# A change to a kernel

A Trainium2 kernel in raw Bass. Each change is traced through the code before it is run; then its result is given, and at the end why.

## The inputs

From the reference program:

~~~python
kernel_name = 'mk_decoder_preln_d1_seqx_r8_83f4bb'
~~~

The reference program's inputs, by name, type and shape:

~~~text
x: float32 [64, 64, 128]
ctx_768: float32 [64, 64, 96]
L0_attn_key: float32 [4, 256, 128]
L0_attn_value: float32 [4, 256, 128]
L0_attn_in_proj_weight: float32 [384, 128]
L0_attn_out_proj_weight: float32 [128, 128]
L0_xattn_Wq: float32 [128, 128]
L0_xattn_bq: float32 [128]
L0_xattn_Wk: float32 [96, 128]
L0_xattn_bk: float32 [128]
L0_xattn_Wv: float32 [96, 128]
L0_xattn_bv: float32 [128]
L0_xattn_W1: float32 [128, 256]
L0_xattn_b1: float32 [256]
L0_xattn_W2: float32 [256, 128]
L0_xattn_b2: float32 [128]
L0_ffn_wq: float32 [128, 128]
L0_ffn_wk: float32 [128, 128]
L0_ffn_wv: float32 [128, 128]
L0_ffn_wo: float32 [128, 128]
L0_ffn_w_router: float32 [128, 8]
L0_ffn_wg: float32 [8, 128, 384]
L0_ffn_wu: float32 [8, 128, 384]
L0_ffn_wd: float32 [8, 384, 128]
L0_ffn_g1: float32 [128]
L0_ffn_g2: float32 [128]
~~~

## The kernel

This version passes the check below. Parts that the changes do not touch are left out, as marked.

~~~python
from contextlib import ExitStack
import numpy as np
import concourse.bass as bass
from concourse import mybir
F32 = mybir.dt.float32
BF16 = mybir.dt.bfloat16
I32 = mybir.dt.int32
ALU = mybir.AluOpType
ACT = mybir.ActivationFunctionType
AX = mybir.AxisListType
P = 128
BATCH, SEQ, E, CE = 64, 64, 128, 96
HEADS, D = 16, 8
TOKENS = BATCH * SEQ
TILE, SUB = 512, 4
TILES = TOKENS // TILE
SUBS = TOKENS // P
EXPERTS, HIDDEN = 8, 384
HC = HIDDEN // P
FF = 256
W_GATE, W_UP, W_DOWN = 0, HIDDEN, 2 * HIDDEN
W_ALL = W_DOWN + HC * E
USED = (2 * TOKENS + EXPERTS * (P - 1)) // P
BLOCKS = USED + 1
UNROLL = 8
DUMMIES = USED - 2 * TOKENS // P
REGION = 2 * TOKENS // P
REGION_BITS = 6
assert REGION == 1 << REGION_BITS and REGION > TOKENS // P
TILES_A = 5
FULL = (2 * TILES_A * TILE - EXPERTS * (P - 1) + P - 1) // P
COVERED = (2 * TILES_A * TILE + EXPERTS * (P - 1)) // P
SEGMENTS = 2 * EXPERTS
ROW = E + 2
HELD = 4
SCALE = float(D) ** -0.5
VW = HEADS * (D + 1)
HALF = HEADS // 2
SLOTS = 4
GROUPS = HEADS // SLOTS
ROWS = P // GROUPS
QUARTER = P // 4
BANKS = 4
C_ID, C_ROT, C_LOW, C_COS, C_SIN, C_MASK, C_IOTA, C_BLK = 0, 128, 256, 384, 448, 512, 640, 648
C_ROW = C_BLK + BLOCKS
C_PAD = C_ROW + 2 * SUBS
C_NEXT = C_PAD + EXPERTS + DUMMIES
C_ALL = C_NEXT + SEGMENTS
N_FIRST_LOADS, N_LOADS = 3, 18
MOVED = 2 * SUB * 16
SCALED_FROM = 10
def slot_row(c):
    h, d = divmod(c, D)
    return h // SLOTS * ROWS + d * SLOTS + h % SLOTS
def by_slot(w):
    return w.rearrange("p (g k d) -> p g d k", g=GROUPS, d=D)
def in_slots(w):
    return w.rearrange("p (g d k) -> p g d k", g=GROUPS, d=D)
def constants():
    c = np.zeros((P, C_ALL), np.float32)
    c[:, C_ID:C_ID + P] = np.eye(P)
    half = D // 2
    for o in range(P):
        d = o % D
        if d < half:
            c[slot_row(o + half), C_ROT + slot_row(o)] = -1.0
        else:
            c[slot_row(o - half), C_ROT + slot_row(o)] = 1.0
    c[:, C_LOW:C_LOW + P] = np.triu(np.ones((P, P)), 1)
# ... lines 70 to 72 left out
    c[:, C_COS:C_COS + SEQ] = np.tile(np.repeat(np.cos(emb).T, SLOTS, axis=0), (GROUPS, 1))
    c[:, C_SIN:C_SIN + SEQ] = np.tile(np.repeat(np.sin(emb).T, SLOTS, axis=0), (GROUPS, 1))
# ... lines 75 to 77 left out
    c[:, C_IOTA:C_IOTA + EXPERTS] = np.arange(EXPERTS)
    c[:, C_BLK:C_BLK + BLOCKS] = np.arange(BLOCKS)
    p, sub = np.arange(P)[:, None], np.arange(SUBS)[None, :]
    for k in range(2):
        c[:, C_ROW + k * SUBS:C_ROW + (k + 1) * SUBS] = k * TOKENS + p * SUBS + sub
    c[:, C_NEXT:C_NEXT + SEGMENTS] = REGION
    c[:, C_NEXT + EXPERTS - 1] = REGION - EXPERTS * REGION
    c[:, C_PAD:C_PAD + EXPERTS + DUMMIES] = 2 * TOKENS + P * np.arange(EXPERTS + DUMMIES)[None, :] + p
    return c
SELF, CROSS, ROTARY = range(3)
KINDS = 3
JOBS = sorted(((t, k) for t in range(TILES) for k in range(KINDS)), key=lambda x: 3 * x[0] + 10 * x[1])
N_JOBS = len(JOBS)
TILE_OF, KIND_OF = [t for t, _ in JOBS], [k for _, k in JOBS]
JOB_OF = {x: n for n, x in enumerate(JOBS)}
DISTANCE = 4
assert all(JOB_OF[t, k + 1] - JOB_OF[t, k] >= DISTANCE for t in range(TILES) for k in range(KINDS - 1))
STEPS = {
    2: {SELF: (((), ("st",)), ((), ("ap",)), ((), ("xT",)), ((), ("k",))),
# ... lines 97 to 111 left out
MOVES = ("s0", "s1", "s2", "s3")
CHOICE = ("c0", "c1", "c2")
TABLES_A, TABLES_B = ("ta0", "ta1", "ta2"), ("tb0", "tb1", "tb2", "tb3", "tb4")
NOT_ON_PE = ("st", "ap", "ap3", "st2", "ap2", "pl") + CHOICE + MOVES + TABLES_A + TABLES_B
def steps_at(n, p, place):
    for away in (-3, -2, -1, 1, 2):
        if 0 <= n + away < N_JOBS and not (away == -2 and n == N_JOBS - 1 and p > 0):
            for name in STEPS[away][KIND_OF[n + away]][p][place]:
                yield name, n + away
    if n == N_JOBS - 1 and place == 1 and p < len(TABLES_A):
        yield TABLES_A[p], n
def first_steps():
    for name in ("st", "ap", "xT", "k", "q", "v"):
        yield name, 0
    for name in ("st", "ap", "xT", "k"):
        yield name, 1
LAST = N_JOBS - 1
TAIL_AT = {
# ... lines 130 to 156 left out
def tail_steps(j):
    return TAIL_AT.get(j, ())
# ... lines 159 to 173 left out
X_BANK, TAIL_BANK, Y_BANKS = 0, 1, (2, 3)
class Use:
    def __init__(self, c, bank, turn):
        self.c, self.bank, self.turn = c, bank, turn
    def filled(self):
        return self.c + 1
    def drained(self):
        return self.turn + 1
# ... lines 182 to 184 left out
    def new(key, bank=None):
        bank = len(uses) % BANKS if bank is None else bank
        uses[key] = Use(len(uses), bank, turns[bank])
        turns[bank] += 1
    def steps(items, bank=None):
        for name, n in items:
            if name in ("st", "st2"):
                norms[name, n] = len(norms) + 1
            if name not in NOT_ON_PE:
                new((name, n), bank)
    def exps(n, p):
        for g in range(2):
            new(("tr", n, p, g))
# ... lines 198 to 203 left out
USES, NORMS, TURNS = count_uses()
THIRDS = {m: 0 for m in range(-1, len(NORMS) + 1)}
for (name, n), m in NORMS.items():
    if name == "st" and KIND_OF[n] == ROTARY:
        THIRDS[m] = TILE_OF[n] + 1
def wait(eng, sem, value):
    if value > 0:
        eng.wait_ge(sem, value)
def build(nc, a, out):
    with ExitStack() as ctx:
        _build(nc, ctx, a, out)
def _build(nc, ctx, a, out):
    def sb(name, shape, dt=F32):
        return ctx.enter_context(nc.sbuf_tensor(name, shape, dt))
    def sem(name):
        return ctx.enter_context(nc.semaphore(name))
# ... lines 220 to 255 left out
    hT = sb("hT", [P, TILE])
    qT = [sb(f"qT{r}", [P, TILE]) for r in range(2)]
    kS = [sb(f"kS{r}", [P, TILE]) for r in range(2)]
    room = [sb(f"room{r}", [P, HEADS * TILE]) for r in range(2)]
    xs = [room[0][:, HALF * TILE + t * TILE:HALF * TILE + (t + 1) * TILE].rearrange("p (s e) -> p s e", s=SUB)
          for t in range(TILES)]
    rope = room[1][:, HALF * TILE:(HALF + 4) * TILE].rearrange("p (k t) -> p k t", k=4)
    kbd = [room[r][:, 0:SLOTS * TILE].rearrange("p (h t) -> p h t", h=SLOTS) for r in range(2)]
    vbd = [sb(f"vbd{r}", [P, 2 * SUB * VW]) for r in range(2)]
    shifted = [sb(f"shifted{r}", [P, HEADS, SEQ]) for r in range(2)]
# ... lines 266 to 283 left out
    region_at = sb("region_at", [P, EXPERTS])
    rank = sb("rank", [P, SUB + 1, EXPERTS])
    pad_at = sb("pad_at", [1, EXPERTS], I32)
    counts_i = sb("counts_i", [1, EXPERTS], I32)
    blocks_i = sb("blocks_i", [1, EXPERTS], I32)
    floors = sb("floors", [1, EXPERTS])
    marks = sb("marks", [1, 3, EXPERTS])
    marks_all = marks[:].rearrange("o k e -> o (k e)")
    done_a, covered, total = [marks[:, k, :] for k in range(3)]
    ended = sb("ended", [1, EXPERTS])
    jump = sb("jump", [1, SEGMENTS])
    ends = [sb(f"ends{k}", [1, SEGMENTS]) for k in range(2)]
    expert_at = sb("expert_at", [1, BLOCKS], I32)
    expert_i = sb("expert_i", [1, 2, BLOCKS], I32)
    base_at = sb("base_at", [1, BLOCKS], I32)
    past = sb("past", [1, 2, BLOCKS * EXPERTS + SEGMENTS * EXPERTS])
    past_sum = sb("past_sum", [1, 2, BLOCKS])
    pads = room[0][:, SLOTS * TILE:SLOTS * TILE + (EXPERTS + DUMMIES) * ROW].rearrange("p (k c) -> p k c", c=ROW)
    spare = room[1][:]
    def spare_pair(at, n):
        return [spare[:, at + r * n:at + (r + 1) * n] for r in range(2)]
    xb_at = SLOTS * TILE
    held_at = [xb_at + UNROLL * ROW, 6 * SLOTS * TILE // 2, 6 * SLOTS * TILE // 2 + W_DOWN, UNROLL * P]
    xbT_at = held_at[2] + W_DOWN
    xb = [spare[:, xb_at + r * ROW:xb_at + (r + 1) * ROW] for r in range(UNROLL)]
    yb = [spare[:, r * P:(r + 1) * P] for r in range(UNROLL)]
    xbT = spare_pair(xbT_at, P)
    th, hh = [spare_pair(HALF * TILE + 2 * k * HIDDEN, HIDDEN) for k in range(2)]
    w_held = [spare[:, at:at + W_DOWN] for at in held_at]
    y_both = [spare[:, k * SUBS * E:(k + 1) * SUBS * E].rearrange("p (s e) -> p s e", e=E) for k in range(2)]
    y_pair = [[room[0][:, (2 * b + k) * TILE:(2 * b + k + 1) * TILE].rearrange("p (s e) -> p s e", e=E) for k in range(2)]
              for b in range(2)]
    residual = room[0][:, HALF * TILE:].rearrange("p (s e) -> p s e", e=E)
    moved_dram = nc.dram_tensor("moved_dram", [(EXPERTS * REGION + DUMMIES) * P, ROW], F32).ap()
    y_dram = nc.dram_tensor("y_dram", [2 * TOKENS + (EXPERTS + DUMMIES) * P, E], F32).ap()
    banks = ctx.enter_context(nc.psum_tensor("ps_s", [P, GROUPS, 512], F32))
    ps_s = banks[:, :, 0:SLOTS * SEQ].rearrange("p g (k s) -> p g k s", k=SLOTS)
    ring = [ctx.enter_context(nc.psum_tensor(f"ring{r}", [P, 512], F32)) for r in range(BANKS)]
# ... lines 322 to 331 left out
    setup_drained = sem("setup_drained")
    x_loaded = [sem(f"x_loaded{t}") for t in range(TILES)]
    ctx_loaded = [sem(f"ctx_loaded{r}") for r in range(2)]
    kbd_loaded = [sem(f"kbd_loaded{r}") for r in range(2)]
# ... lines 336 to 365 left out
    y_stored = [sem(f"y_stored{r}") for r in range(UNROLL)]
# ... lines 367 to 370 left out
    PARTS = 8
# ... lines 372 to 375 left out
    def used(*key):
        return USES[key]
    chain = [0]
    def in_turn(dve, ins):
        chain[0] += 1
        ins.then_inc(dve_chain, 1)
        dve.wait_ge(dve_chain, chain[0])
    numbers = const[:, C_IOTA:C_IOTA + EXPERTS].unsqueeze(1).broadcast_to([P, SUB, EXPERTS])
    def per_expert(x):
        return x.unsqueeze(2).broadcast_to([P, SUB, EXPERTS])
# ... lines 386 to 399 left out
    def hot_dve(dve, n):
        V = nc.vector
        in_turn(dve, V.tensor_reduce(first_at[:, 0], keyed[:, 0], AX.X, ALU.min))
        in_turn(dve, V.tensor_tensor(chosen[:, 0], numbers, per_expert(first_at[:, 0]), ALU.is_equal))
        in_turn(dve, V.scalar_tensor_tensor(keyed[:, 1], chosen[:, 0], float(EXPERTS), keyed[:, 1], ALU.mult, ALU.add))
        in_turn(dve, V.tensor_reduce(first_at[:, 1], keyed[:, 1], AX.X, ALU.min))
        in_turn(dve, V.tensor_tensor(chosen[:, 1], numbers, per_expert(first_at[:, 1]), ALU.is_equal))
    def carry_dve(dve, n):
        V, t = nc.vector, TILE_OF[n]
        V.tensor_copy(carried[:, 0, :], region_at[:] if t == 0 else carried[:, SUB, :])
        in_turn(dve, V.tensor_tensor(sel[:], chosen[:, 0], chosen[:, 1], ALU.add))
        for s in range(SUB):
            add = V.tensor_tensor(carried[:, s + 1, :], carried[:, s, :], sel[:, s, :], ALU.add)
            if s < SUB - 1:
                in_turn(dve, add)
            else:
                add.then_inc(sel_ready, 1)
    def place_dve(dve, n):
# ... lines 418 to 424 left out
        V.tensor_copy(pos_i[r][:], pos_f[:])
        rows = const[:, C_ROW:C_ROW + 2 * SUBS].rearrange("p (k s) -> p k s", k=2)[:, :, t * SUB:(t + 1) * SUB]
        V.tensor_copy(moved[r][:].bitcast(I32)[:, :, :, E], rows)
        dve.wait_ge(weight_ready, t + 1)
        in_turn(dve, V.tensor_scalar(wsum[:], w1st[:], 2.0, 2.0, ALU.mult, ALU.add))
        in_turn(dve, V.reciprocal(moved[r][:, 0, :, E + 1], wsum[:]))
        V.tensor_tensor(moved[r][:, 1, :, E + 1], w1st[:], moved[r][:, 0, :, E + 1], ALU.mult).then_inc(rows_known, 1)
    def row_blocks(dve, out, add):
        V = nc.vector
        in_turn(dve, V.tensor_scalar(counts_i[:], rank[0:1, SUB, :], float(add), None, ALU.add))
        in_turn(dve, V.tensor_scalar(blocks_i[:], counts_i[:], 7, None, ALU.logical_shift_right))
        in_turn(dve, V.tensor_copy(out, blocks_i[:]))
        first = const[0:1, C_IOTA:C_IOTA + EXPERTS]
        in_turn(dve, V.scalar_tensor_tensor(out, first, -float(REGION), out, ALU.mult, ALU.add))
    def sums(dve, src, n):
        V, k, b = nc.vector, 1, 0
        while k < n:
            V.tensor_copy(ends[b][:, 0:k], src[:, 0:k])
            in_turn(dve, V.tensor_tensor(ends[b][:, k:n], src[:, k:n], src[:, 0:n - k], ALU.add))
            src, b, k = ends[b], 1 - b, 2 * k
        return src[:, 0:n]
    def passed(dve, at, jumps, j):
        V, n = nc.vector, jumps.shape[1]
        block = const[0:1, C_BLK:C_BLK + j]
        sides = [past[:, k, 0:j * n].rearrange("o (j n) -> o j n", n=n) for k in range(2)]
        def wide(x):
            return x.unsqueeze(1).broadcast_to([1, j, n])
        in_turn(dve, V.tensor_tensor(sides[0], block.unsqueeze(2).broadcast_to([1, j, n]), wide(at), ALU.is_ge))
        in_turn(dve, V.tensor_tensor(sides[1], sides[0], wide(jumps), ALU.mult))
        in_turn(dve, V.reduce_sum(past_sum[:, 0, 0:j], sides[1], AX.X))
        in_turn(dve, V.tensor_tensor(past_sum[:, 1, 0:j], past_sum[:, 0, 0:j], block, ALU.add))
    def table_out(dve, lo, hi):
        V, n = nc.vector, hi - lo
        V.tensor_scalar(base_at[:, lo:hi], past_sum[:, 1, 0:n], float(P), None, ALU.mult)
        in_turn(dve, V.tensor_copy(expert_i[:, 0, 0:n], past_sum[:, 1, 0:n]))
        in_turn(dve, V.tensor_scalar(expert_i[:, 1, 0:n], expert_i[:, 0, 0:n], REGION_BITS, None,
                                     ALU.logical_shift_right))
        V.tensor_scalar(expert_at[:, lo:hi], expert_i[:, 1, 0:n], float(EXPERTS - 1), float(W_ALL),
                        ALU.min, ALU.mult).then_inc(experts_known, 1)
    def table_a_dve(dve, name):
        V = nc.vector
        if name == "ta0":
            row_blocks(dve, floors[:], 0)
            V.tensor_scalar(jump[:, 0:EXPERTS], floors[:], -1.0, float(REGION), ALU.mult, ALU.add)
            sums(dve, floors, EXPERTS)
        elif name == "ta1":
            passed(dve, ends[0][:, 0:EXPERTS], jump[:, 0:EXPERTS], FULL)
            table_out(dve, 0, FULL)
        else:
            in_turn(dve, V.tensor_scalar(ended[:], ends[0][:, 0:EXPERTS], float(FULL), None, ALU.min))
            V.tensor_copy(done_a[:, 0:1], ended[:, 0:1])
            V.tensor_tensor(done_a[:, 1:], ended[:, 1:], ended[:, 0:EXPERTS - 1], ALU.subtract)
            row_blocks(dve, covered, P - 1)
    def table_b_dve(dve, name):
        V, n = nc.vector, USED - FULL
        if name == "tb0":
            V.tensor_copy(pad_at[:], rank[0:1, SUB, :]).then_inc(pads_known, 1)
            row_blocks(dve, total, P - 1)
        elif name == "tb1":
            last = marks_all[:, 3 * EXPERTS - 1:3 * EXPERTS]
            in_turn(dve, V.tensor_tensor(jump[:], marks_all[:, 1:1 + SEGMENTS], marks_all[:, EXPERTS:], ALU.subtract))
            in_turn(dve, V.tensor_scalar(jump[:, SEGMENTS - 1:], last, -1.0, None, ALU.mult))
            in_turn(dve, V.tensor_tensor(jump[:], jump[:], const[0:1, C_NEXT:C_NEXT + SEGMENTS], ALU.add))
            in_turn(dve, V.tensor_tensor(past[:, 0, 0:SEGMENTS], marks_all[:, EXPERTS:], marks_all[:, 0:SEGMENTS],
                                         ALU.subtract))
        elif name == "tb2":
            sums(dve, past[:, 0, 0:SEGMENTS], SEGMENTS)
        elif name == "tb3":
            passed(dve, ends[1][:], jump[:], n)
        else:
            in_turn(dve, V.tensor_tensor(past_sum[:, 1, 0:n], past_sum[:, 1, 0:n],
                                         done_a[:, 0:1].broadcast_to([1, n]), ALU.add))
            table_out(dve, FULL, USED)
    def blocks(step):
        for j in range(USED):
            step(*divmod(j, UNROLL))
    def later(eng, sem_, value):
        if value > 0:
            eng.wait_ge(sem_, value)
    def there(i, c):
        return 0 <= i * UNROLL + c < USED
    g_bank = [banks[:, r, 0:HIDDEN] for r in range(2)]
    u_bank = [banks[:, 2 + r, 0:HIDDEN] for r in range(2)]
    x_bank = ring[X_BANK][:, 0:P]
    y_bank = [ring[b][:, 0:E] for b in Y_BANKS]
    first_load = COVERED + UNROLL - 2
    LOAD_AT = {first_load + 3 * t: t for t in range(TILES_A)}
    ADD_AT = {first_load + 3 * t + 2 + k: (t, k) for t in range(TILES_A) for k in range(2)}
    STORE_AT = {first_load + 3 * t + 5: t for t in range(TILES_A)}
    def y_at(t):
        if t < TILES_A:
            return y_pair[t % 2]
        sl = slice(t * SUB, (t + 1) * SUB)
        return [y_both[k][:, sl, :] for k in range(2)]
    def add_y(dve, t, k):
        V, y, sl = nc.vector, y_at(t), slice(t * SUB, (t + 1) * SUB)
        if k == 0:
            dve.wait_ge(base_ready, t + 1)
            dve.wait_ge(y_loaded[t], 32)
            V.tensor_tensor(y[0], y[0], residual[:, sl, :], ALU.add).then_inc(first_added, 1)
        else:
            dve.wait_ge(first_added, t + 1)
            V.tensor_tensor(residual[:, sl, :], y[0], y[1], ALU.add).then_inc(summed, 1)
    def load_y(eng, t):
        if 2 <= t < TILES_A:
            eng.wait_ge(summed, t - 1)
        for k in range(2):
            y_k = y_dram[k * TOKENS:(k + 1) * TOKENS].rearrange("(p s) e -> p s e", p=P)
            eng.dma_start(y_at(t)[k], y_k[:, t * SUB:(t + 1) * SUB, :]).then_inc(y_loaded[t], 16)
    def store_out(eng, t):
        eng.wait_ge(summed, t + 1)
        eng.dma_start(out_t[t], residual[:, t * SUB:(t + 1) * SUB, :]).then_inc(stored, 16)
    def experts_sp(sp):
        def store_pads():
            sp.wait_ge(pads_known, 1)
            for e in range(EXPERTS):
                at = sp.value_load(pad_at[0:1, e:e + 1], min_val=0, max_val=(EXPERTS * REGION - 1) * P)
                sp.dma_start(moved_dram[bass.ds(at, P), :], pads[:, e, :]).then_inc(pads_stored, 16)
        sp.wait_ge(experts_known, 1)
        for r in range(2):
            sp.wait_ge(rows_moved[r], MOVED * ((TILES_A + 1 - r) // 2))
        for j in range(USED):
            r = j % UNROLL
            if j == FULL:
                store_pads()
                sp.wait_ge(experts_known, 2)
                for k in range(2):
                    sp.wait_ge(rows_moved[k], MOVED * TILES // 2)
                sp.wait_ge(pads_stored, 16 * (EXPERTS + DUMMIES))
            if j >= UNROLL:
                sp.wait_ge(y_stored[r], 16 * (j // UNROLL))
            at = sp.value_load(base_at[0:1, j:j + 1], min_val=0, max_val=(EXPERTS * REGION + DUMMIES - 1) * P)
            sp.dma_start(xb[r], moved_dram[bass.ds(at, P), :]).then_inc(xb_loaded[r], 16)
        for r in range(UNROLL):
            sp.wait_ge(y_stored[r], 16 * ((USED - r + UNROLL - 1) // UNROLL))
        for t in range(TILES_A, TILES):
            load_y(sp, t)
        for t in range(TILES):
            if t not in [STORE_AT[j] for j in STORE_AT if j < USED]:
                store_out(sp, t)
        sp.wait_ge(stored, 16 * TILES)
    def experts_pool(pool, steps):
        G = nc.gpsimd
        steps(tail_steps(-1))
        for j in range(USED):
            r = j % UNROLL
            pool.wait_ge(y_copied, j + 1)
            G.indirect_dma_start(out=y_dram, in_=yb[r], in_offset=None,
                                 out_offset=bass.IndirectOffsetOnAxis(ap=xb[r].bitcast(I32)[:, E:E + 1], axis=0))\
             .then_inc(y_stored[r], 16)
            steps(tail_steps(j))
    def experts_pe(pe, steps):
# ... lines 577 to 579 left out
        def expert(i, c):
            j = i * UNROLL + c
            at = expert_at[0:1, j:j + 1]
            if j == FULL:
                pe.wait_ge(experts_known, 2)
            return pe.value_load(at, min_val=0, max_val=(EXPERTS - 1) * W_ALL)
        def weights(at, column, n):
            span = (EXPERTS - 1) * W_ALL + n
            return w_exp[:].rearrange("p x c -> p (x c)")[:, column:column + span][:, bass.ds(at, n)]
        def rows_T(i, c):
            r = c % UNROLL
            pe.wait_ge(xb_loaded[r], (i + c // UNROLL) * 16 + 16)
            later(pe, xbT_copied, i * UNROLL + c)
            nc.tensor.transpose(x_bank, xb[r][:, 0:E], ident).then_inc(xbT_filled, 1)
        def gate_up(i, c):
            j, r = i * UNROLL + c, c % 2
            pe.wait_ge(xbT_copied, j + 1)
            pe.wait_ge(w_copied, j + 1)
            later(pe, h_ready, j - 1)
            for bank, column in ((g_bank, W_GATE), (u_bank, W_UP)):
                for k in range(HC):
                    w = w_held[c % HELD][:, column + k * P:column + (k + 1) * P]
                    last = mm(bank[r][:, k * P:(k + 1) * P], w, xbT[r], start=True, stop=True)
            last.then_inc(gu_filled, 1)
        def down(i, c, e):
            j, r = i * UNROLL + c, c % 2
            pe.wait_ge(h_ready, j + 1)
            later(pe, y_copied, j - 1)
            for k in range(HC):
                last = mm(y_bank[r], hh[r][:, k * P:(k + 1) * P], weights(e, W_DOWN + k * E, E),
                          start=(k == 0), stop=(k == HC - 1))
            last.then_inc(y_filled, 1)
# ... lines 612 to 617 left out
        def step(i, c):
            e = expert(i, c)
            if there(i, c + 3):
                rows_T(i, c + 3)
            if there(i, c + 2):
                gate_up(i, c + 2)
            down(i, c, e)
            steps(tail_steps(i * UNROLL + c))
        blocks(step)
    def experts_act(act, steps):
        def hold_weights(i, c):
            j = i * UNROLL + c
            at = expert_at[0:1, j:j + 1]
            if j == FULL:
                act.wait_ge(experts_known, 2)
            e = act.value_load(at, min_val=0, max_val=(EXPERTS - 1) * W_ALL)
            span = (EXPERTS - 1) * W_ALL + W_DOWN
            w = w_exp[:].rearrange("p x c -> p (x c)")[:, 0:span][:, bass.ds(e, W_DOWN)]
            later(act, gu_filled, j - HELD + 1)
            nc.scalar.activation(w_held[c % HELD], w, ACT.Copy).then_inc(w_copied, 1)
        def rows_out(i, c):
            j = i * UNROLL + c
            act.wait_ge(xbT_filled, j + 1)
            later(act, gu_filled, j - 1)
            nc.scalar.activation(xbT[c % 2], x_bank, ACT.Copy).then_inc(xbT_copied, 1)
        def tanh(i, c):
            j, r = i * UNROLL + c, c % 2
            act.wait_ge(gu_filled, j + 1)
            later(act, h_ready, j - 1)
            nc.scalar.activation(th[r], g_bank[r], ACT.Tanh, scale=0.5).then_inc(tanh_ready, 1)
# ... lines 648 to 657 left out
        def step(i, c):
            if there(i, c + 3):
                rows_out(i, c + 3)
                hold_weights(i, c + 3)
            if there(i, c + 2):
                tanh(i, c + 2)
            j = i * UNROLL + c
            if j in LOAD_AT:
                for r in range(UNROLL):
                    act.wait_ge(y_stored[r], 16 * ((COVERED - r + UNROLL - 1) // UNROLL))
                load_y(act, LOAD_AT[j])
            if j in STORE_AT:
                store_out(act, STORE_AT[j])
            steps(tail_steps(i * UNROLL + c))
        blocks(step)
    def experts_dve(dve, steps):
        V = nc.vector
        def gate(i, c):
            j, r = i * UNROLL + c, c % 2
            dve.wait_ge(tanh_ready, j + 1)
            V.scalar_tensor_tensor(th[r], th[r], 1.0, g_bank[r], ALU.add, ALU.mult).then_inc(gated, 1)
            later(dve, y_filled, j - 1)
            dve.wait_ge(gated, j + 1)
            V.tensor_tensor(hh[r], th[r], u_bank[r], ALU.mult).then_inc(h_ready, 1)
        def copy_y(i, c):
            r = c % UNROLL
            dve.wait_ge(y_filled, i * UNROLL + c + 1)
            later(dve, y_stored[r], (i + c // UNROLL) * 16)
            V.tensor_scalar(yb[r], y_bank[c % 2], xb[r][:, E + 1:E + 2], None, ALU.mult).then_inc(y_copied, 1)
        gate(0, 0)
        gate(0, 1)
        steps(tail_steps(-1))
        def step(i, c):
            if there(i, c + 2):
                gate(i, c + 2)
            copy_y(i, c)
            if i * UNROLL + c in ADD_AT:
                add_y(dve, *ADD_AT[i * UNROLL + c])
            steps(tail_steps(i * UNROLL + c))
        blocks(step)
    def combine_dve(dve):
        for t in range(TILES_A, TILES):
            for k in range(2):
                add_y(dve, t, k)
    block = ctx.enter_context(nc.Block())
    x_t = a["x"].rearrange("b q e -> (b q) e").rearrange("(t s p) e -> t p s e", s=SUB, p=P)
    c_t = a["ctx_768"].rearrange("b q e -> (b q) e").rearrange("(t s p) e -> t p s e", s=SUB, p=P)
    out_t = out.rearrange("b q e -> (b q) e").rearrange("(t s p) e -> t p s e", s=SUB, p=P)
    def column(name, lo=0):
        return a[name][lo:lo + P].rearrange("(p o) -> p o", o=1)
    def nothing(n, p):
        pass
    @block.sync
    def _(sp):
        def load_x(t):
            sp.dma_start(xs[t], x_t[t]).then_inc(x_loaded[t], 16)
        def load_ctx(t):
            if t >= 2:
                sp.wait_ge(ring_filled, used("cT", JOB_OF[t - 2, CROSS]).filled())
            sp.dma_start(cin[t % 2][:], c_t[t]).then_inc(ctx_loaded[t % 2], 16)
        first = [(w_given[:, 0:3, :], a["L0_attn_in_proj_weight"].rearrange("(k p) e -> p k e", p=P)),
                 (const[:], a["const"]), (w_given[:, 3, :], a["L0_attn_out_proj_weight"])]
        assert len(first) == N_FIRST_LOADS
        load_x(0)
        for dst, src in first:
# ... lines 723 to 751 left out
        def store_dummies():
            sp.wait_ge(pads_ready, 1)
            for k in range(DUMMIES):
                rows = (EXPERTS * REGION + k) * P
                sp.dma_start(moved_dram[rows:rows + P, :], pads[:, EXPERTS + k, :]).then_inc(pads_stored, 16)
        def load_experts():
            sp.dma_start(w_exp[:, :, W_GATE:W_UP], a["L0_ffn_wg"].rearrange("x p h -> p x h"))\
              .then_inc(experts_loaded, 16)
            sp.dma_start(w_exp[:, :, W_UP:W_DOWN], a["L0_ffn_wu"].rearrange("x p h -> p x h"))\
              .then_inc(experts_loaded, 16)
            for k in range(HC):
                sp.dma_start(w_exp[:, :, W_DOWN + k * E:W_DOWN + (k + 1) * E],
                             a["L0_ffn_wd"][:, k * P:(k + 1) * P, :].rearrange("x p e -> p x e"))\
                  .then_inc(experts_loaded, 16)
# ... lines 766 to 783 left out
    def _(pe):
        mm = nc.tensor.matmul
        setup = banks[:, 2, :].rearrange("p (k c) -> p k c", c=P)
        def setup_first():
            pe.wait_ge(first_loaded, 16 * N_FIRST_LOADS)
            for k in range(4):
                last = nc.tensor.transpose(setup[:, k, :], w_given[:, k, :], ident)
            last.then_inc(setup_filled, 1)
            pe.wait_ge(setup_drained, 1)
        def setup_rotated():
# ... lines 794 to 804 left out
            pe.wait_ge(setup_drained, 3)
        def transposes(ps_g, src, rows=P):
            for s in range(SUB):
                last = nc.tensor.transpose(ps_g[0:rows, s * P:(s + 1) * P], src[:, s, :], ident)
            return last
        def values(ps_g, src, w):
            halves = w.rearrange("p (k q d) -> p q k d", q=2, d=D)
            for b in range(2 * SUB):
                for q in range(2):
                    o = ps_g[SEQ * q:SEQ * q + SEQ, b * SEQ:(b + 1) * SEQ].rearrange("p (k d) -> p k d", d=D)
                    last = mm(o, src[:, b * SEQ:(b + 1) * SEQ], halves[:, q], start=True, stop=True)
            return last
        def drained(u):
            pe.wait_ge(ring_drained[u.bank], u.drained())
        def free(u):
            wait(pe, ring_drained[u.bank], u.drained() - 1)
        def use(name, n):
# ... lines 822 to 841 left out
            elif name == "rk":
                pe.wait_ge(sel_ready, t + 1)
                pe.wait_ge(pool_const, 2)
            else:
                drained(used("cT" if kind == CROSS and name != "q" else "xT", n))
            free(u)
            if name == "xT":
# ... lines 849 to 855 left out
            elif name == "wo":
                w = w_a[:, 3, :] if kind == SELF else w_f[:, 5, :]
                for s in range(SUB):
                    last = mm(ps_g[:, s * P:(s + 1) * P], oT[:, s * P:(s + 1) * P], w, start=True, stop=True)
# ... lines 860 to 869 left out
                    last = mm(ps_g[:, s * EXPERTS:(s + 1) * EXPERTS], hT[:, s * P:(s + 1) * P], w_r[:],
                              start=True, stop=True)
            elif name == "rk":
                rank = ps_g[:, 0:SUB * EXPERTS].rearrange("p (s e) -> p s e", s=SUB)
                mm(rank, const[:, C_LOW:C_LOW + P], sel[:], start=True, stop=False)
                last = mm(rank, ones[:], carried[:, 0:SUB, :], start=False, stop=True)
                if t in (TILES_A - 1, TILES - 1):
                    last = mm(ps_g[:, SUB * EXPERTS:(SUB + 1) * EXPERTS], ones[:], carried[:, SUB, :],
                              start=True, stop=True)
            elif name == "v":
                src, w = {SELF: (xT, w_a[:, 2, :]), CROSS: (cT, w_x[0:CE, 2, :]), ROTARY: (xT, w_f[:, 2, :])}[kind]
                last = values(ps_g, src, w)
            else:
                w = {(SELF, "q"): w_a[:, 0, :], (SELF, "k"): w_a[:, 1, :], (CROSS, "q"): w_xqk[:, 0, :],
                     (CROSS, "k"): w_xqk[0:CE, 1, :], (ROTARY, "q"): w_f[:, 0, :], (ROTARY, "k"): w_f[:, 1, :],
                     (ROTARY, "qr"): w_f[:, 3, :], (ROTARY, "kr"): w_f[:, 4, :]}[kind, name]
                last = mm(ps_g[:], w, (cT if kind == CROSS and name == "k" else xT)[:], start=True, stop=True)
            last.then_inc(ring_filled, 1)
        def scores(n, p):
# ... lines 889 to 891 left out
            if causal:
                for quarter in range(4):
                    out_rows = slice(QUARTER * quarter, QUARTER * quarter + QUARTER)
                    for g in range(GROUPS):
                        some = slice(QUARTER * g, QUARTER * g + QUARTER)
                        mm(ps_s[out_rows, g], identb[some, some],
                           maskb[some, quarter % 2].unsqueeze(1).broadcast_to([QUARTER, SLOTS, SEQ]),
                           start=True, stop=False)
            if p == 0:
                pe.wait_ge(kbd_loaded[r], 16 * SLOTS * (n // 2 + 1))
                if KIND_OF[n] == ROTARY:
                    pe.wait_ge(q_rotated, TILE_OF[n] + 1)
                else:
                    drained(used("q", n))
            for b in range(2):
                tok = (2 * p + b) * SEQ
                for g in range(GROUPS):
                    some = slice(ROWS * g, ROWS * g + ROWS)
                    last = mm(ps_s[SEQ * b:SEQ * b + SEQ, g], qT[r][some, tok:tok + SEQ], kbd[r][some, :, tok:tok + SEQ],
                              start=not causal, stop=True)
            last.then_inc(scores_ready, 1)
        def transpose_scores(n, p):
            pe.wait_ge(centered, n * SUB + p + 1)
            flat = shifted[p % 2][:].rearrange("p h k -> p (h k)")
            for g in range(2):
                u = used("tr", n, p, g)
                free(u)
                for k in range(4):
                    c = (4 * g + k) * P
                    last = nc.tensor.transpose(ring[u.bank][:, k * P:(k + 1) * P], flat[:, c:c + P], ident)
                last.then_inc(ring_filled, 1)
# ... lines 923 to 937 left out
        def steps(items):
            for name, n in items:
                use(name, n)
# ... lines 941 to 950 left out
    def _(act):
# ... lines 952 to 966 left out
        def apply(n):
            m, t, kind = NORMS["st", n], TILE_OF[n], KIND_OF[n]
            act.wait_ge(factors_ready, m)
            r = m % 2
            for s in range(SUB):
                bias = shift[r][:, 1 if kind == ROTARY else 0, s:s + 1]
                scale = (rboth if kind == ROTARY else rstd)[r][:, s:s + 1]
                last = nc.scalar.activation(xh[:, s, :], xs[t][:, s, :], ACT.Identity, bias=bias, scale=scale)
            last.then_inc(normed, 1)
        def apply_third(n):
            m, t = NORMS["st", n], TILE_OF[n]
            r = m % 2
            for s in range(SUB):
                last = nc.scalar.activation(fres[t % 4][:, s, :], xs[t][:, s, :], ACT.Identity,
                                            bias=shift[r][:, 0, s:s + 1], scale=rstd[r][:, s:s + 1])
            last.then_inc(third_rows, 1)
        def apply_rms(n):
            m, t = NORMS["st2", n], TILE_OF[n]
            act.wait_ge(factors_ready, m)
            wait(act, rows_moved[t % 2], MOVED * (t // 2))
            for s in range(SUB):
                last = nc.scalar.activation(hn[t % 2][:, s, :], hres[:, s, :], ACT.Copy, scale=rstd[m % 2][:, s:s + 1])
            last.then_inc(normed, 1)
        def values_out(u, n):
            act.wait_ge(ring_filled, u.filled())
            v = vbd[n % 2][:].rearrange("p (k c) -> p k c", c=2 * (D + 1))
            ps = ring[u.bank][:].rearrange("p (k c) -> p k c", c=D)
            for q in range(2):
                rows = slice(SEQ * q, SEQ * q + SEQ)
                last = nc.scalar.activation(v[rows, :, q * (D + 1):q * (D + 1) + D], ps[rows], ACT.Copy)
            last.then_inc(ring_drained[u.bank], 1)
        def use(name, n):
# ... lines 999 to 1005 left out
            elif name in ("lg", "rk"):
# ... lines 1007 to 1009 left out
                    wait(act, sel_ready, t)
                    act.wait_ge(ring_filled, u.filled())
                    nc.scalar.activation(logits[:], ps[:, 0:SUB, :], ACT.Copy).then_inc(ring_drained[u.bank], 1)
                else:
                    wait(act, rows_known, t)
                    act.wait_ge(ring_filled, u.filled())
                    rows = SUB + 1 if t in (TILES_A - 1, TILES - 1) else SUB
                    nc.scalar.activation(rank[:, 0:rows, :], ps[:, 0:rows, :], ACT.Copy)\
                      .then_inc(ring_drained[u.bank], 1)
                    act.wait_ge(gap_ready, t + 1)
                    nc.scalar.activation(w1st[:], gap[:], ACT.Exp).then_inc(weight_ready, 1)
            if name in MOVES + CHOICE + TABLES_A + TABLES_B or name in ("pl", "st", "ap", "ap3", "st2", "ap2", "wo", "ff", "lg", "rk", "qr", "kr") or (kind == ROTARY and name in ("q", "k")):
                return
            u = used(name, n)
            if name == "v":
                values_out(u, n)
                return
            if name == "k":
                wait(act, kbd_loaded[r], 16 * SLOTS * (n // 2))
# ... lines 1029 to 1043 left out
            elif name == "q":
                ins = (nc.scalar.activation(qT[r][:], ps_g[:], ACT.Identity, bias=bias_qk[:, 0:1]) if kind == CROSS
                       else nc.scalar.activation(qT[r][:], ps_g[:], ACT.Copy))
            elif name == "k":
                ins = (nc.scalar.activation(kS[r][:], ps_g[:], ACT.Identity, bias=bias_qk[:, 1:2]) if kind == CROSS
                       else nc.scalar.activation(kS[r][:], ps_g[:], ACT.Copy))
            ins.then_inc(ring_drained[u.bank], 1)
        def steps(items):
            for name, n in items:
                use(name, n)
# ... lines 1054 to 1078 left out
    def _(dve):
        V = nc.vector
        def shift_scores(n, p):
            pair = n * SUB + p
            dve.wait_ge(scores_ready, pair + 1)
            V.reduce_max(rmax[p % 2][:].rearrange("p (g k) -> p g k", g=GROUPS), ps_s, AX.X).then_inc(rmax_ready, 1)
            if pair >= 2:
                dve.wait_ge(ring_filled, used("tr", *divmod(pair - 2, SUB), 1).filled())
            dve.wait_ge(rmax_ready, pair + 1)
            V.tensor_tensor(shifted[p % 2][:].rearrange("p (g k) s -> p g k s", g=GROUPS), ps_s,
                            rmax[p % 2][:].rearrange("p (g k) -> p g k", g=GROUPS).unsqueeze(3)
                            .broadcast_to([P, GROUPS, SLOTS, SEQ]), ALU.subtract)\
             .then_inc(centered, 1)
        def normalise(n, p):
            r, u = n % 2, used("att", n, p)
            dve.wait_ge(ring_filled, u.filled())
            o = ring[u.bank][:, 0:VW].rearrange("p (h c) -> p h c", h=HEADS)
            V.reciprocal(rden[p % 2][:], o[:, :, D]).then_inc(rden_ready, 1)
            dve.wait_ge(rden_ready, n * SUB + p + 1)
            V.tensor_tensor(att[r][:, p, :].rearrange("p (h d) -> p h d", h=HEADS), o[:, :, 0:D],
                            rden[p % 2][:].unsqueeze(2).broadcast_to([P, HEADS, D]), ALU.mult)\
             .then_inc(ring_drained[u.bank], 1)
        def stats_of(m, src):
            wait(dve, mv_ready, m - 1)
            for s in range(SUB):
                last = V.bn_stats(stats[:, s, :], src[:, s, :])
            last.then_inc(stats_ready, 1)
            wait(dve, factors_ready, m - 2)
            dve.wait_ge(stats_ready, m)
            for s in range(SUB):
                last = V.bn_aggr(mv[m % 2][:, s, :], stats[:, s, :])
            last.then_inc(mv_ready, 1)
        def table(c):
            return const[:, c:c + SEQ].unsqueeze(1).broadcast_to([P, 2 * SUB, SEQ])
        def by_seq(ap):
            return ap.rearrange("p (b q) -> p b q", q=SEQ)
# ... lines 1115 to 1162 left out
        def steps(items):
            for name, n in items:
                use(name, n)
# ... lines 1166 to 1192 left out
    def _(pool):
        G = nc.gpsimd
# ... lines 1195 to 1201 left out
        def step(out_, x, y, op, last=None):
            wait(pool, pool_step, count[0])
            ins = G.tensor_tensor(out_, x, y, op)
            ins.then_inc(pool_step, 1)
            count[0] = count[0] + 1
            if last is not None:
                pool.wait_ge(pool_step, count[0])
                pool.sem_inc(last, 1)
# ... lines 1210 to 1227 left out
        def rms(m):
            r = m % 2
            var, mean = mv[r][:, :, 1], mv[r][:, :, 0]
            pool.wait_ge(mv_ready, m)
            wait(pool, normed, m - 2)
            wait(pool, third_rows, THIRDS[m - 2])
            step(pt[:, 0, :], mean, mean, ALU.mult)
            step(pt[:, 1, :], pt[:, 0, :], var, ALU.add)
            step(pt[:, 2, :], pt[:, 1, :], eps6, ALU.add)
            step(rstd[r][:], pt[:, 2, :], neg_half, ALU.pow, factors_ready)
# ... lines 1238 to 1268 left out
        def steps(items):
            for name, n in items:
                use(name, n)
# ... lines 1272 to 1294 left out
INPUTS = ["x", "ctx_768", "L0_attn_in_proj_weight", "L0_attn_out_proj_weight",
# ... lines 1296 to 1299 left out
def kernel(**inputs):
# ... lines 1301 to 1307 left out
    args = {n[3:]: nc.dram_tensor(n, v.shape, _mybir.dt.from_np(v.dtype), kind="ExternalInput").ap()
            for n, v in arrays.items()}
    out = nc.dram_tensor("out", (BATCH, SEQ, E), F32, kind="ExternalOutput").ap()
# ... lines 1311 to 1314 left out
~~~

## The check

Each version is built for the chip and then run in the instruction-level simulator with its race detector on. The run must end, and the outputs must be finite and agree with the reference within bounds. A version can fail by a data race, a semaphore race, a deadlock, NaN or inf, wrong values, a read of memory that it has not written, or a refusal by the build. The simulator fills memory that was never written with NaN and refuses most reads of bytes that still belong to an earlier tile. The race detector takes semaphore waits and drains, with what follows from them, as order. Queue order serves between TensorE's matmuls and transposes, except in the row-tile case below; on another engine it does not order a compute instruction's write after an earlier compute instruction's read, whatever the distance. It also counts as data races, when nothing orders them, two engines on one PSUM bank and 32-partition quadrant, reads included; two matmuls from different row tiles of one tiling mode into one bank and quadrant; and two Pool instructions in which different Q7 cores both read or both write the same 16 partitions, the cores being counted from each operand's start partition. A wait on an engine's compute instruction covers its earlier compute instructions. Most reads of SBUF or PSUM bytes last written under another tensor's name are refused, padding included.

## Change 1, to the kernel above

~~~diff
--- before.py
+++ after.py
@@ -29,8 +29,9 @@
 assert REGION == 1 << REGION_BITS and REGION > TOKENS // P
 TILES_A = 5
 FULL = (2 * TILES_A * TILE - EXPERTS * (P - 1) + P - 1) // P
-COVERED = (2 * TILES_A * TILE + EXPERTS * (P - 1)) // P
-SEGMENTS = 2 * EXPERTS
+COVERED = [(2 * (t + 1) * TILE + EXPERTS * (P - 1)) // P for t in range(TOKENS // TILE)]
+COUNTED = range(TILES_A - 1, TOKENS // TILE)
+SEGMENTS = len(COUNTED) * EXPERTS
 ROW = E + 2
 HELD = 4
 SCALE = float(D) ** -0.5
@@ -81,7 +82,7 @@
     for k in range(2):
         c[:, C_ROW + k * SUBS:C_ROW + (k + 1) * SUBS] = k * TOKENS + p * SUBS + sub
     c[:, C_NEXT:C_NEXT + SEGMENTS] = REGION
-    c[:, C_NEXT + EXPERTS - 1] = REGION - EXPERTS * REGION
+    c[:, C_NEXT + EXPERTS - 1:C_NEXT + SEGMENTS - 1:EXPERTS] = REGION - EXPERTS * REGION
     c[:, C_PAD:C_PAD + EXPERTS + DUMMIES] = 2 * TOKENS + P * np.arange(EXPERTS + DUMMIES)[None, :] + p
     return c
 SELF, CROSS, ROTARY = range(3)
@@ -287,16 +288,17 @@
     counts_i = sb("counts_i", [1, EXPERTS], I32)
     blocks_i = sb("blocks_i", [1, EXPERTS], I32)
     floors = sb("floors", [1, EXPERTS])
-    marks = sb("marks", [1, 3, EXPERTS])
+    marks = sb("marks", [1, len(COUNTED) + 1, EXPERTS])
     marks_all = marks[:].rearrange("o k e -> o (k e)")
-    done_a, covered, total = [marks[:, k, :] for k in range(3)]
+    done_a = marks[:, 0, :]
+    covered = {t: marks[:, k + 1, :] for k, t in enumerate(COUNTED)}
     ended = sb("ended", [1, EXPERTS])
     jump = sb("jump", [1, SEGMENTS])
     ends = [sb(f"ends{k}", [1, SEGMENTS]) for k in range(2)]
     expert_at = sb("expert_at", [1, BLOCKS], I32)
     expert_i = sb("expert_i", [1, 2, BLOCKS], I32)
     base_at = sb("base_at", [1, BLOCKS], I32)
-    past = sb("past", [1, 2, BLOCKS * EXPERTS + SEGMENTS * EXPERTS])
+    past = sb("past", [1, 2, (USED - FULL) * SEGMENTS])
     past_sum = sb("past_sum", [1, 2, BLOCKS])
     pads = room[0][:, SLOTS * TILE:SLOTS * TILE + (EXPERTS + DUMMIES) * ROW].rearrange("p (k c) -> p k c", c=ROW)
     spare = room[1][:]
@@ -429,6 +431,8 @@
         in_turn(dve, V.tensor_scalar(wsum[:], w1st[:], 2.0, 2.0, ALU.mult, ALU.add))
         in_turn(dve, V.reciprocal(moved[r][:, 0, :, E + 1], wsum[:]))
         V.tensor_tensor(moved[r][:, 1, :, E + 1], w1st[:], moved[r][:, 0, :, E + 1], ALU.mult).then_inc(rows_known, 1)
+        if TILES_A <= t < (TILES - 1):
+            row_blocks(dve, covered[t], P - 1)
     def row_blocks(dve, out, add):
         V = nc.vector
         in_turn(dve, V.tensor_scalar(counts_i[:], rank[0:1, SUB, :], float(add), None, ALU.add))
@@ -474,14 +478,14 @@
             in_turn(dve, V.tensor_scalar(ended[:], ends[0][:, 0:EXPERTS], float(FULL), None, ALU.min))
             V.tensor_copy(done_a[:, 0:1], ended[:, 0:1])
             V.tensor_tensor(done_a[:, 1:], ended[:, 1:], ended[:, 0:EXPERTS - 1], ALU.subtract)
-            row_blocks(dve, covered, P - 1)
+            row_blocks(dve, covered[TILES_A - 1], P - 1)
     def table_b_dve(dve, name):
         V, n = nc.vector, USED - FULL
         if name == "tb0":
             V.tensor_copy(pad_at[:], rank[0:1, SUB, :]).then_inc(pads_known, 1)
-            row_blocks(dve, total, P - 1)
+            row_blocks(dve, covered[(TILES - 1)], P - 1)
         elif name == "tb1":
-            last = marks_all[:, 3 * EXPERTS - 1:3 * EXPERTS]
+            last = marks_all[:, EXPERTS + SEGMENTS - 1:EXPERTS + SEGMENTS]
             in_turn(dve, V.tensor_tensor(jump[:], marks_all[:, 1:1 + SEGMENTS], marks_all[:, EXPERTS:], ALU.subtract))
             in_turn(dve, V.tensor_scalar(jump[:, SEGMENTS - 1:], last, -1.0, None, ALU.mult))
             in_turn(dve, V.tensor_tensor(jump[:], jump[:], const[0:1, C_NEXT:C_NEXT + SEGMENTS], ALU.add))
@@ -490,7 +494,7 @@
         elif name == "tb2":
             sums(dve, past[:, 0, 0:SEGMENTS], SEGMENTS)
         elif name == "tb3":
-            passed(dve, ends[1][:], jump[:], n)
+            passed(dve, ends[0][:], jump[:], n)
         else:
             in_turn(dve, V.tensor_tensor(past_sum[:, 1, 0:n], past_sum[:, 1, 0:n],
                                          done_a[:, 0:1].broadcast_to([1, n]), ALU.add))
@@ -507,10 +511,11 @@
     u_bank = [banks[:, 2 + r, 0:HIDDEN] for r in range(2)]
     x_bank = ring[X_BANK][:, 0:P]
     y_bank = [ring[b][:, 0:E] for b in Y_BANKS]
-    first_load = COVERED + UNROLL - 2
-    LOAD_AT = {first_load + 3 * t: t for t in range(TILES_A)}
-    ADD_AT = {first_load + 3 * t + 2 + k: (t, k) for t in range(TILES_A) for k in range(2)}
-    STORE_AT = {first_load + 3 * t + 5: t for t in range(TILES_A)}
+    LOADS = (51, 54, 57, 60, 62, 64, 67)
+    LOAD_AT = {j: t for t, j in enumerate(LOADS)}
+    ADD_AT = {j + 2 + k: (t, k) for t, j in enumerate(LOADS) for k in range(2)}
+    STORE_AT = {j + 5: t for t, j in enumerate(LOADS) if j + 5 < USED}
+    assert all(j >= COVERED[max(t, TILES_A - 1)] + 4 for t, j in enumerate(LOADS))
     def y_at(t):
         if t < TILES_A:
             return y_pair[t % 2]
@@ -525,10 +530,10 @@
         else:
             dve.wait_ge(first_added, t + 1)
             V.tensor_tensor(residual[:, sl, :], y[0], y[1], ALU.add).then_inc(summed, 1)
-    def load_y(eng, t):
+    def load_y(eng, t, choices=range(2)):
         if 2 <= t < TILES_A:
             eng.wait_ge(summed, t - 1)
-        for k in range(2):
+        for k in choices:
             y_k = y_dram[k * TOKENS:(k + 1) * TOKENS].rearrange("(p s) e -> p s e", p=P)
             eng.dma_start(y_at(t)[k], y_k[:, t * SUB:(t + 1) * SUB, :]).then_inc(y_loaded[t], 16)
     def store_out(eng, t):
@@ -557,11 +562,8 @@
             sp.dma_start(xb[r], moved_dram[bass.ds(at, P), :]).then_inc(xb_loaded[r], 16)
         for r in range(UNROLL):
             sp.wait_ge(y_stored[r], 16 * ((USED - r + UNROLL - 1) // UNROLL))
-        for t in range(TILES_A, TILES):
-            load_y(sp, t)
-        for t in range(TILES):
-            if t not in [STORE_AT[j] for j in STORE_AT if j < USED]:
-                store_out(sp, t)
+        load_y(sp, (TILES - 1), (0,))
+        store_out(sp, (TILES - 1))
         sp.wait_ge(stored, 16 * TILES)
     def experts_pool(pool, steps):
         G = nc.gpsimd
@@ -664,12 +666,16 @@
             j = i * UNROLL + c
             if j in LOAD_AT:
                 for r in range(UNROLL):
-                    act.wait_ge(y_stored[r], 16 * ((COVERED - r + UNROLL - 1) // UNROLL))
+                    act.wait_ge(y_stored[r], 16 * ((COVERED[max(LOAD_AT[j], TILES_A - 1)] - r + UNROLL - 1) // UNROLL))
                 load_y(act, LOAD_AT[j])
             if j in STORE_AT:
                 store_out(act, STORE_AT[j])
             steps(tail_steps(i * UNROLL + c))
         blocks(step)
+        for r in range(UNROLL):
+            act.wait_ge(y_stored[r], 16 * ((USED - r + UNROLL - 1) // UNROLL))
+        load_y(act, (TILES - 1), (1,))
+        store_out(act, (TILES - 1) - 1)
     def experts_dve(dve, steps):
         V = nc.vector
         def gate(i, c):
@@ -696,9 +702,8 @@
             steps(tail_steps(i * UNROLL + c))
         blocks(step)
     def combine_dve(dve):
-        for t in range(TILES_A, TILES):
-            for k in range(2):
-                add_y(dve, t, k)
+        for k in range(2):
+            add_y(dve, (TILES - 1), k)
     block = ctx.enter_context(nc.Block())
     x_t = a["x"].rearrange("b q e -> (b q) e").rearrange("(t s p) e -> t p s e", s=SUB, p=P)
     c_t = a["ctx_768"].rearrange("b q e -> (b q) e").rearrange("(t s p) e -> t p s e", s=SUB, p=P)
@@ -873,7 +878,7 @@
                 rank = ps_g[:, 0:SUB * EXPERTS].rearrange("p (s e) -> p s e", s=SUB)
                 mm(rank, const[:, C_LOW:C_LOW + P], sel[:], start=True, stop=False)
                 last = mm(rank, ones[:], carried[:, 0:SUB, :], start=False, stop=True)
-                if t in (TILES_A - 1, TILES - 1):
+                if t in COUNTED:
                     last = mm(ps_g[:, SUB * EXPERTS:(SUB + 1) * EXPERTS], ones[:], carried[:, SUB, :],
                               start=True, stop=True)
             elif name == "v":
@@ -1013,7 +1018,7 @@
                 else:
                     wait(act, rows_known, t)
                     act.wait_ge(ring_filled, u.filled())
-                    rows = SUB + 1 if t in (TILES_A - 1, TILES - 1) else SUB
+                    rows = SUB + 1 if t in COUNTED else SUB
                     nc.scalar.activation(rank[:, 0:rows, :], ps[:, 0:rows, :], ACT.Copy)\
                       .then_inc(ring_drained[u.bank], 1)
                     act.wait_ge(gap_ready, t + 1)
~~~

### Trace

1. The diff, hunk by hunk.
 - `COVERED` becomes a list over tiles; `COUNTED` is tiles 4 to 7; `SEGMENTS` goes from 16 to 32.
 - The `C_NEXT` columns get a strided wrap value.
 - `marks` grows to 5 rows; `covered` becomes a dict; `past` is resized; `jump`, `ends` and `const` follow `SEGMENTS`.
 - `place_dve` runs `row_blocks` for tiles 5 and 6, reading `rank` and writing `marks`.
 - `table_a_dve`, `table_b_dve`: new names, a new `last`, and `passed` reads `ends[0]`.
 - `LOADS` gives `LOAD_AT` and `ADD_AT` for tiles 0 to 6, and `STORE_AT` for tiles 0 to 5.
 - `load_y` takes `choices`.
 - SP's end loads one half of tile 7 and stores it. ACT waits per tile, and after its loop loads the other half and stores tile 6.
 - `combine_dve` adds tile 7 only.
 - PE and ACT compute the extra `rank` row for every tile in `COUNTED`.

2. Constants. `USED` = 9208 // 128 = 71, `FULL` = 4231 // 128 = 33, `DUMMIES` = 7. `COVERED[t]` = 8(t+1)+7, so 47, 55, 63, 71 for t = 4..7. The wrap columns `7:31:8` are 7, 15, 23; column 31 keeps `REGION`, which sends the walk from expert 7 to the dummy region. The old code likewise left column 15 alone. This is consistent.

3. Table B. `marks_all` has 40 elements. `marks_all[:, 1:33]` minus `marks_all[:, 8:40]` has 32 elements; `last` is element 39. Segment i starts at marks[i] and ends at marks[8+i]; segment 7 is followed by marks[8], the start of expert 0 in the next stage. `sums` with n = 32 doubles k through 1, 2, 4, 8, 16, writing `ends` 0, 1, 0, 1, 0, so the result is in `ends[0]`, as `passed(dve, ends[0][:], ...)` reads. With n = 8 it is three rounds, also `ends[0]`. `past` needs 38 * 32 = 1216 in table B and 33 * 8 = 264 in table A; 1216 are held. Closed.

4. Does the new `row_blocks` in `place_dve` read `rank` before ACT writes it? `dve.wait_ge(weight_ready, t + 1)` waits for an ACT instruction that follows the `rank` copy, so that write is covered. Row `SUB` is written for t = 5, 6 since both are in `COUNTED`, and PE fills those PSUM columns before `last.then_inc(ring_filled, 1)`.

5. Can ACT overwrite `rank` for tile 6 while tile 5's `row_blocks` reads it? `rows_known` is incremented before `row_blocks`, so `wait(act, rows_known, t)` does not cover the read. ACT also waits for `ring_filled` of rk(6), and PE's rk(6) waits for `sel_ready` 7, set by `carry_dve` of tile 6. If that comes after `place_dve` of tile 5 in DVE's order, the chain waits inside `row_blocks` close it. The step order is in left-out lines (use, TAIL_AT), so this one stays unproved and carries little weight.

6. Schedule of the loads. `LOADS` 51, 54, 57, 60, 62, 64, 67 for tiles 0..6. The assert needs 51 for tiles 0 to 4, 59 for tile 5 and 67 for tile 6; all hold. `ADD_AT` keys are 53, 54, 56, 57, 59, 60, 62, 63, 64, 65, 66, 67, 69, 70: distinct, all below 71, in tile order. `STORE_AT` is 56, 59, 62, 65, 67, 69 for tiles 0..5; 72 is dropped, and ACT stores tile 6 after the loop, SP tile 7. `stored` reaches 128.

7. Deadlock? At j = 62 ACT waits for `summed` 3, added by DVE at step 60, which needs `tanh` of block 62 from ACT's step 60. That is done. At j = 67 `store_out` of tile 4 needs `summed` 5, from DVE step 65, whose `gate` needs block 67's tanh from ACT step 65. No cycle. The increments of `base_ready` are in left-out lines.

8. `y_stored` counts for tile 5: (55 - r + 7) // 8 is 7 for r = 0..6 and 6 for r = 7, exactly blocks 0 to 54. For tile 6, blocks 0 to 62. Each slot has one scatter in flight because `copy_y` waits for the previous one, so the waits are unambiguous.

9. Where do the early loads of tiles 5 and 6 land? `y_at(t)` is unchanged: `if t < TILES_A: return y_pair[t % 2]`, else `y_both[k][:, sl, :]`. `y_both` is a view of `spare`, that is `room[1]`, at column k * 4096 + t * 512. Tile 5: columns 2560..3071 and 6656..7167. Tile 6: 3072..3583 and 7168..7679. In the kernel before the change, these loads were issued by SP only after all 71 `y_stored` counts.

10. What else lives in those columns during the expert loop? `yb` 0..1023. `xb[r]` at 2048 + 130 r: slot 3 is 2438..2567, slot 4 is 2568..2697, slot 5 is 2698..2827, slot 6 is 2828..2957, slot 7 is 2958..3087. `held_at` = [3088, 6144, 6912, 1024], each 768 long: `w_held[0]` 3088..3855, `w_held[1]` 6144..6911, `w_held[2]` 6912..7679. `xbT` starts at 7680. So tile 5's load covers `xb` slots 4 to 6 whole, parts of slots 3 and 7, and parts of `w_held[1]` and `w_held[2]`. Tile 6's covers parts of `xb[7]`, `w_held[0]` and `w_held[2]`.

11. Are those slots still in use at ACT's step 64? ACT has issued `hold_weights` for block 67 and tanh for block 66. Blocks 67 to 70 use `xb` slots 3 to 6. SP loads block 68 into `xb[4]` after `sp.wait_ge(y_stored[4], 128)`, i.e. block 60. PE's `rows_T` reads it, `copy_y` reads its column E + 1, and the scatter reads its index column E.

12. Does anything order them? Before `load_y(act, 5)` ACT waits only for blocks 0 to 54 in `y_stored`; `load_y` adds its `summed` wait only for `2 <= t < TILES_A`, so none for tile 5. Its own `gu_filled` waits reach at most block 66. None covers block 68's load into `xb[4]` or its later readers, and SP waits for nothing from ACT's load. Two DMAs, on SP and ACT, write columns 2568..2697 unordered; the Trainium skill's DMA page says nothing orders DMAs across the 16 engines and that the completion semaphore is the ordering available.

13. `w_held` too: at j = 65 ACT's `hold_weights` for block 68 writes `w_held[0]`, and at j = 66 block 69 writes `w_held[1]` (6144..6911) with no wait on `y_loaded[5]`, while the DMA writes 6656..6911. A second unordered write pair.

14. Weighing. Tables, schedule and counters close. The finding in steps 9 to 13 exists on every schedule: tile 5's y rows share bytes with live `xb` and `w_held` slots without any wait. Wrong values, possibly bad scatter indices, would follow from the same overlap, but the race detector has the unordered accesses directly. The forecast is a data race in `room[1]`.

Verdict before the run: it fails with a data race (chance of passing: 3 in 100).

### Result

The version failed with a data race.

~~~text
RaceCondition: Single-core race (core 0)
WRITE(room1) without proper synchronization with prior op READ(room1) that updates y_stored4 to 128, but this WRITE only waited on y_stored4 >= 112. The current op is SDMA packets on HWDGE queue of Activation (qActDynamicHW) engines 0,1,2,3,4,5,6,7,8,9,10,11,12,13,14,15 (#13 on engine 0).
Prior Instruction I-18533 :  PL DMACopy out=[dt.float32@y_dram_set:[[128, 10112], [1, 128]]] in=[dt.float32@room1_set+512:[[8192, 128], [1, 128]], dt.int32@room1_set+2696:[[8192, 128], [1, 1]], R[Pool_last_index_18531]] queue=qPoolDynamic mode=Copy oob_is_err=True cce_op=AluOpType.bypass single_packet=False ant_dge_precooked=False  update:S[y_stored4]+=16
Current Instruction I-14854 : ACT DMACopy wait:S[y_stored7]>=96 out=[dt.float32@room1_set+2560:[[8192, 128], [1, 512]]] in=[dt.float32@y_dram_set+2560:[[4096, 128], [1, 512]]] queue=qActDynamicHW mode=Copy oob_is_err=True cce_op=AluOpType.bypass single_packet=False ant_dge_precooked=True  update:S[y_loaded5]+=16
~~~

## Trying a fix

Steps 9 to 13 found it: ACT's load into `y_loaded5` writes `room1` from 2560 over `xb[4]`, whose column 2696 block 60's scatter reads (`y_stored4` 128; the load waited for 112). Tiles 5 and 6 need storage outside live `room[1]`; `y_pair`, guarded by `summed`, supplies it.

~~~diff
--- before.py
+++ after.py
@@ -518,5 +518,5 @@
     assert all(j >= COVERED[max(t, TILES_A - 1)] + 4 for t, j in enumerate(LOADS))
     def y_at(t):
-        if t < TILES_A:
+        if t < TILES - 1:
             return y_pair[t % 2]
         sl = slice(t * SUB, (t + 1) * SUB)
@@ -532,5 +532,5 @@
             V.tensor_tensor(residual[:, sl, :], y[0], y[1], ALU.add).then_inc(summed, 1)
     def load_y(eng, t, choices=range(2)):
-        if 2 <= t < TILES_A:
+        if 2 <= t < TILES - 1:
             eng.wait_ge(summed, t - 1)
         for k in choices:
~~~

Tiles 5 and 6 now reuse `room[0]` columns 0 to 2047. Their loads wait for `summed` 4 and 5, which DVE gives at steps 63 and 65, before ACT steps 64 and 67 need them, so no cycle appears. Tile 7 keeps `y_both` behind all 71 `y_stored` counts. The risks left are the `rank` order of step 5 and the unseen `base_ready` increments; both are likely sound, since the run reached the late loads. Chance of passing: 88 in 100.

The patched version passed the check.

The run confirms that tiles 5 and 6 can use `y_pair` under the `summed` waits; the patched version was not run on a chip. The patch cures the overlap, keeping the early loads and tile 7's split. It gives up only separate storage: tile 5's load waits for tile 3's sum, tile 6's for tile 4's. "into `y_loaded5`" is loose: the load writes `room1` and increments that semaphore. The remark on `rank` and `base_ready` guessed at left-out lines.

## Why change 1 failed

The rule comes from the message: a DMA's write needs a wait that covers the earlier read of the same bytes by another queue's DMA. Before the change, SP loaded these tiles only after the `y_stored` counts of all 71 blocks.

A chip would be harmed too (not run). The DMA page says nothing orders DMAs across the 16 engines except a wait on a completion semaphore, and the load can replace rows, row indices or held weights of blocks in progress.

The trace in hindsight. The forecast was right. Steps 9 to 12 decided it. Step 12 chose block 68's load into `xb[4]` as the pair; the message names an earlier scatter, the same overlap with the same cause. Step 13's overlap with `w_held` is real too, and the patched version lacks it: of the y rows, only tile 7's are still loaded into `room[1]`, after all 71 blocks' scatters. Step 5 rested on left-out lines; the patched version keeps that `row_blocks` call and shows no race in the simulator. The tables and waits of steps 3, 7 and 8 also stay in the patched version, which ran to the end.

To carry over. When a load is moved earlier, list what else lives in its destination columns at the new time, and check that the waits cover every earlier read and write of those bytes and not only the producer of the data being loaded. Check too that whatever writes those bytes later is ordered after the load and after the reads of the loaded data.
